# A change to a kernel

A Trainium2 kernel in raw Bass. Each change is traced through the code before it is run; then its result is given, and at the end why.

## The inputs

From the reference program:

~~~python
kernel_name = 'mk_gnn_ffn_d4_gnn_r8_af9ec4'
~~~

The reference program's inputs, by name, type and shape:

~~~text
x: float32 [384, 512]
src: int32 [6144]
dst: int32 [6144]
L0_gnn_Wv: float32 [512, 512]
L0_gnn_bv: float32 [512]
L0_gnn_Ww: float32 [1024, 1024]
L0_gnn_bw: float32 [1024]
L0_gnn_Wa: float32 [128, 1]
L0_gnn_ba: float32 [1]
L0_gnn_gamma: float32 [512]
L0_gnn_beta: float32 [512]
L1_gnn_W0: float32 [512, 512]
L1_gnn_b0: float32 [512]
L1_gnn_W1: float32 [512, 512]
L1_gnn_b1: float32 [512]
L1_gnn_W2: float32 [512, 512]
L1_gnn_b2: float32 [512]
L1_gnn_gn_weight: float32 [512]
L1_gnn_gn_bias: float32 [512]
L1_gnn_gn_mean_scale: float32 [512]
L1_ffn_w_up: float32 [256, 512]
L1_ffn_w_down: float32 [512, 256]
L2_gnn_W: float32 [512, 512]
L2_gnn_b: float32 [512]
L2_ffn_w_gating: float32 [512, 6]
L2_ffn_gamma: float32 [512]
L2_ffn_w1: float32 [6, 512, 256]
L2_ffn_w2: float32 [6, 256, 512]
L3_gnn_W_self: float32 [512, 512]
L3_gnn_W_neigh: float32 [512, 512]
L3_gnn_bias: float32 [512]
L3_gnn_gamma: float32 [512]
L3_gnn_beta: float32 [512]
L3_ffn_gate_w: float32 [64, 512]
L3_ffn_gate_b: float32 [64]
L3_ffn_w1: float32 [64, 512, 256]
L3_ffn_w3: float32 [64, 512, 256]
L3_ffn_w2: float32 [64, 256, 512]
~~~

## The kernel

This version passes the check below. Parts that the changes do not touch are left out, as marked.

~~~python
from contextlib import ExitStack
import concourse.bass as bass
from concourse import mybir
N = 384
D = 512
E = 6144
P = 128
NT = N // P
KD = D // P
ET = E // P
H = 8
HD = D // H
HW = 2 * HD
HV = HD + 1
# ... lines 15 to 17 left out
G3, TOPG, K3 = 8, 4, 8
ROUTED_SCALE = 2.5
LN_EPS = 1e-5
EPS = 1e-5
NEG = -3.0e38
NEG_FLOOR = -1.0e37
# ... lines 24 to 32 stand in the diff
NPAIR = (E3 + NOV) // 2
NOH = 4
NSM = 3
NXG = 4
f32 = mybir.dt.float32
bf16 = mybir.dt.bfloat16
# ... lines 39 to 48 left out
def build(nc, a, out):
    ctx = ExitStack()
    with ctx:
# ... lines 52 to 54 left out
        def S(name):
            if name not in sems:
                sems[name] = ctx.enter_context(nc.semaphore(name))
            return sems[name]
        tab_src = nc.dram_tensor("tab_src", (N, ROW), f32, kind="Internal").ap()
        tab_dst = nc.dram_tensor("tab_dst", (N, ROW), f32, kind="Internal").ap()
        score = nc.dram_tensor("score", (N * N, H), f32, kind="Internal").ap()
        tok_tab = nc.dram_tensor("tok_tab", (N, D), f32, kind="Internal").ap()
        slot_tab = nc.dram_tensor("slot_tab", (N * E3, 4), i32, kind="Internal").ap()
        pick_out = nc.dram_tensor("pick_out", (N * K3, D), f32, kind="Internal").ap()
        R1 = sb("R1", 18432)
        R2 = sb("R2", 18688)
        WK = R1[:, 15360:18432]
        x_s = sb("x_s", NT * D)
        xn_s = sb("xn_s", NT * D)
# ... lines 70 to 72 left out
        rows = sb("rows", 4 * D)
        cols = sb("cols", 28)
        gateb = sb("gateb", E3)
        ident = sb("ident", P)
        ident16 = sb("ident16", 2 * P, f16)
        identb = sb("identb", P, bf16)
        onesb = sb("onesb", P, bf16)
        before_s = sb("before_s", 2 * P)
        ones, tri = before_s[:, 0:P], before_s[:, P:2 * P]
# ... lines 82 to 88 left out
        e_i = sb("e_i", 3 * ET, i32)
        e_f = sb("e_f", 4 * ET)
        e_h = sb("e_h", 2 * ET, f16)
        w_e = sb("w_e", ET * H)
# ... lines 93 to 96 left out
        sm = sb("sm", 1536)
# ... lines 98 to 100 left out
        xT = xT_s[:, :].rearrange("p (k n) -> p k n", k=KD)
        cnt = cnt_s[:, :].rearrange("p (t n) -> p t n", t=NT)
        cntI = cntI_s[:, :].rearrange("p (t n) -> p t n", t=NT)
        src_i, dst_i, row_i = (e_i[:, j * ET:(j + 1) * ET] for j in range(3))
        src_f, dst_f, key_f, dup_f = (e_f[:, j * ET:(j + 1) * ET] for j in range(4))
        src_h, dst_h = e_h[:, 0:ET], e_h[:, ET:2 * ET]
        w_e3 = w_e[:, :].rearrange("p (t h) -> p t h", h=H)
        rec4 = rec[:, :].rearrange("p (t k c) -> p t k c", t=NT, k=K3)
        def r1(o, n, **kw):
# ... lines 110 to 121 stand in the diff
        pT = [xT_s[:, 512 * j:512 * j + 512] for j in range(3)] + [r1(10240 + 512 * j, 512) for j in range(15)]
        wbuf = [r1(3072 * j, 3072) for j in range(5)] + [R2[:, 7680 + 3072 * j:10752 + 3072 * j] for j in range(3)]
        w13 = [w[:, 0:2048].rearrange("p (k n) -> p k n", k=KD) for w in wbuf]
        w2e = [w[:, 2048:3072].rearrange("p (c n) -> p c n", c=2) for w in wbuf]
        L1W = R2[:, 0:6144].rearrange("p (l k n) -> p l k n", l=3, k=KD)
        F2W2 = R2[:, 0:6144].rearrange("p (e c n) -> p e c n", e=E2, c=2)
        F2W1 = R2[:, 6144:12288].rearrange("p (e k n) -> p e k n", e=E2, k=KD)
        L2W = R2[:, 12288:14336].rearrange("p (k n) -> p k n", k=KD)
        L3S = R2[:, 14336:16384].rearrange("p (k n) -> p k n", k=KD)
        L3N = R2[:, 16384:18432].rearrange("p (k n) -> p k n", k=KD)
        gateW = R2[:, 18432:18688].rearrange("p (k n) -> p k n", k=KD)
        B0 = 6144
        V = [R2[:, o:o + H * HV].rearrange("p (h c) -> p h c", c=HV) for o in (B0, B0 + H * HV, B0 + 5120)]
        wu = R2[:, B0 + 1536:B0 + 2560]
        wd = R2[:, B0 + 2560:B0 + 3584]
        bvr = R2[:, B0 + 3584:B0 + 4096]
        g0r = R2[:, B0 + 4096:B0 + 4608]
        b0r = R2[:, B0 + 4608:B0 + 5120]
# ... lines 140 to 145 stand in the diff
        yr = R2[:, 4096:5632].rearrange("p (t d) -> p t d", t=NT)
        xws = WK[:, 0:1536].rearrange("p (t d) -> p t d", t=NT)
        gT = WK[:, 1536:3072].rearrange("p (k n) -> p k n", k=KD)
        y6 = R2[:, 12288:13824].rearrange("p (t d) -> p t d", t=NT)
        ye7 = R2[:, 4096:5632].rearrange("p (t d) -> p t d", t=NT)
        hid = [WK[:, 768 * j:768 * j + 768].rearrange("p (c n) -> p c n", c=2) for j in range(2)]
        xg = [R2[:, D * j:D * j + D] for j in range(NXG)]
        xeT = [R2[:, 2048 + D * j:2048 + D * j + D].rearrange("p (k n) -> p k n", k=KD) for j in range(2)]
        act = [R2[:, 3072 + F3 * j:3072 + F3 * j + F3] for j in range(2)]
        hmid = [R2[:, 3584 + F3 * j:3584 + F3 * j + F3] for j in range(2)]
        hT = [R2[:, 4096 + F3 * j:4096 + F3 * j + F3].rearrange("p (c n) -> p c n", c=2) for j in range(2)]
        y_part = [[R2[:, 4608 + 768 * j + 256 * c:4864 + 768 * j + 256 * c].bitcast(bf16) for c in range(3)] for j in range(2)]
        y_left = R2[:, 6144:6656]
        spread = [R2[:, 6656 + N // 2 * j:6656 + N // 2 * (j + 1)].bitcast(bf16) for j in range(NSM)]
        rest_y, rest_oh = R2[:, 4608:5120], R2[:, 5120:5120 + N]
        slot_oh = [R2[:, 16896 + N * j:16896 + N * j + N].rearrange("p (t n) -> p t n", t=NT) for j in range(NOH)]
        b2r, b3r, g3r, be3r = (rows[:, D * j:D * j + D] for j in range(4))
# ... lines 163 to 196 left out
        pb = [ctx.enter_context(nc.psum_tensor(f"bank{j}", [P, 512], f32)) for j in range(8)]
# ... lines 198 to 201 left out
        def V_(name, n):
            if name not in small:
                small[name] = sm[:, used[0]:used[0] + n]
                used[0] += n
                assert used[0] <= 1536
            return small[name]
        xin, srcd, dstd = a["x"], a["src"], a["dst"]
        tiles = "(t p) d -> p t d"
        chunks = "(k p) n -> p k n"
        def rest(eng, one_expert, before=None, after=None):
# ... lines 212 to 220 left out
                    after()
        block = ctx.enter_context(nc.Block())
        @block.sync
        def _(sp):
            sp.dma_start(x3, xin.rearrange(tiles, p=P)).then_inc(S("x_loaded"), 16)
# ... lines 226 to 245 stand in the diff
            slots = slot_tab.rearrange("(s p e) c -> s p (e c)", s=NT, p=P)
            for q in range(NT):
                sp.dma_start(slots[q], slot0[:, :]).then_inc(S("slots_filled"), 16)
            sp.wait_ge(S("V_ready"), NT)
            for j in range(2):
                sp.wait_ge(S(f"scores_stored{j}"), 8 * ET)
            for i in range(NT):
                sp.dma_start(mt[i], score[N * P * i:N * P * (i + 1), :].rearrange("(p n) h -> p n h", p=P)).then_inc(S(f"read_back{i}"), 16)
            for j, name in enumerate(("L2_b", "L3_bias", "L3_gamma", "L3_beta")):
                sp.dma_start(rows[:, D * j:D * j + D], a[name].partition_broadcast(P)).then_inc(S("rows_loaded"), 16)
            sp.dma_start(gateb[:, :], a["L3_gate_b"].partition_broadcast(P)).then_inc(S("rows_loaded"), 16)
            sp.dma_start(wg, a["L2_w_gating"].rearrange(chunks, p=P)).then_inc(S("weights_loaded"), 16)
            sp.dma_start(cols[:, :], a["fcols"]).then_inc(S("rows_loaded"), 16)
            sp.dma_start(L2W, a["L2_W"].rearrange(chunks, p=P)).then_inc(S("weights_loaded"), 16)
            sp.dma_start(L3S, a["L3_self"].rearrange(chunks, p=P)).then_inc(S("weights_loaded"), 16)
            sp.dma_start(L3N, a["L3_neigh"].rearrange(chunks, p=P)).then_inc(S("weights_loaded"), 16)
            sp.dma_start(gateW, a["L3_gate_w"].rearrange(chunks, p=P)).then_inc(S("weights_loaded"), 16)
            sp.wait_ge(S("x_ready"), NT * 0 + NT)
            for l in range(3):
                sp.dma_start(L1W[:, l], a[f"L1_W{l}"].rearrange(chunks, p=P)).then_inc(S(f"L1W{l}_loaded"), 16)
# ... lines 266 to 284 left out
            for e in range(E3, E3 + NOV):
                over_e = sp.value_load(over_id[0:1, e - E3:e - E3 + 1], min_val=0, max_val=E3 - 1)
                sp.wait_ge(S("y_psum"), (e - NWB) // 2 + 1)
                sp.dma_start(wbuf[e % NWB], a["L3_w"][bass.ds(over_e, 1)].rearrange("e p n -> p (e n)")).then_inc(S(f"expert_w{e % NWB}"), 16)
            def load_rest(sp, s, e, nth_):
                sp.wait_ge(S("rest_turn"), nth_)
                sp.dma_start(rest_rec[:, :], slot_tab.rearrange("(s p e) c -> s p e c", s=NT, p=P)[s, :, bass.ds(e, 1), :]).then_inc(S("rest_loaded"), 16)
                sp.dma_start(wbuf[0], a["L3_w"][bass.ds(e, 1)].rearrange("e p n -> p (e n)")).then_inc(S("rest_loaded"), 16)
# ... lines 293 to 298 left out
        def _(pool):
# ... lines 300 to 305 left out
            step(pool.memset(ident[:, :], 0.0))
            step(pool.affine_select(out=ident[:, :], in_=ident[:, :], compare_op=ALU.not_equal, fill=1.0, base=0,
                                    pattern=[[-1, P]], channel_multiplier=1))
            step(pool.memset(ones[:, :], 1.0))
            step(pool.affine_select(out=tri[:, :], in_=ones[:, :], compare_op=ALU.is_gt, fill=0.0, base=0,
                                    pattern=[[-1, P]], channel_multiplier=1))
            step(pool.affine_select(out=trib[:, :], in_=ones[:, :], compare_op=ALU.is_gt, fill=0.0, base=0,
                                    pattern=[[1, P]], channel_multiplier=-1))
            step(pool.tensor_copy(identb[:, :], ident[:, :]))
            step(pool.tensor_copy(onesb[:, :], ones[:, :]))
# ... lines 316 to 320 left out
            step(pool.affine_select(out=t8, in_=t8, compare_op=ALU.is_gt, fill=0.0, base=0,
                                    pattern=[[1, G3], [-1, G3]], channel_multiplier=0))
            s4 = slot0[:, :].rearrange("p (e c) -> p e c", c=4)
            for c, value in enumerate((N, N * K3, 0, 0)):
                pool.memset(s4[:, :, c], value).then_inc(S("no_token_ready"), 1)
            step(pool.memset(rec[:, :], 0))
            step(pool.iota(iota_m[:, :], pattern=[[1, N]], base=-N, channel_multiplier=0, **imprecise))
            step(pool.iota(tok_w4[:, :, :, 0], pattern=[[P, NT], [0, E3]], base=-N, channel_multiplier=1, **imprecise))
            step(pool.iota(over_tw4[:, :, :, 0], pattern=[[P, NT], [0, NOV]], base=-N, channel_multiplier=1, **imprecise))
# ... lines 330 to 350 stand in the diff
                    pool.wait_ge(S("rows_added"), t - NGD + 1)
                pool.indirect_dma_start(out=gd[j], out_offset=None, in_=tab_dst[:, :],
                                        in_offset=bass.IndirectOffsetOnAxis(ap=dst_i[:, t:t + 1], axis=0)).then_inc(S(f"edge_rows{j}"), 16)
            def scatter_score(t):
                pool.wait_ge(S("w_ready"), t + 1)
                if t >= 2:
                    pool.wait_ge(S(f"scores_stored{t % 2}"), 16 * (t // 2))
# ... lines 358 to 375 stand in the diff
            for j, w in enumerate((wu, wd)):
                q = wq[:, 1024 * j:1024 * j + 1024]
                step(pool.tensor_scalar(q, w, half_sc[:, j:j + 1], None, ALU.is_gt))
                step(pool.tensor_scalar(w, w, half_sc[:, 2 + j:3 + j], None, ALU.is_lt))
                pool.tensor_tensor(out=q, in0=q, in1=w, op=ALU.subtract).then_inc(S("wq_ready"), 1)
# ... lines 381 to 388 left out
            def gather_tokens(i):
# ... lines 390 to 393 left out
                pool.indirect_dma_start(out=xg[j], out_offset=None, in_=tok_tab[:, :],
                                        in_offset=bass.IndirectOffsetOnAxis(ap=slot_tok[:, i:i + 1], axis=0),
# ... lines 396 to 400 left out
            def scatter_records():
                pool.wait_ge(S("slots_filled"), 16 * NT)
                for t in range(NT):
                    pool.wait_ge(S("picks_ready"), t + 1)
                    for k in range(K3):
                        c = t * K3 + k
                        pool.indirect_dma_start(out=slot_tab[:, :], out_offset=bass.IndirectOffsetOnAxis(ap=pick_row[:, c:c + 1], axis=0),
                                                in_=rec4[:, t, k, :], in_offset=None, bounds_check=N * E3 - 1,
# ... lines 409 to 412 left out
            def move_rest(pool, s, e, nth_):
                pool.wait_ge(S("rest_loaded"), nth_ * 32)
                hold(0)
                pool.indirect_dma_start(out=xg[0], out_offset=None, in_=tok_tab[:, :],
                                        in_offset=bass.IndirectOffsetOnAxis(ap=rest_rec[:, 0:1], axis=0),
# ... lines 418 to 422 left out
        def _(pe):
            def transposes(norm, t, src=xn3):
                pe.wait_ge(S("xn_ready"), nth(norm, t + 1))
                for k in range(KD):
                    last = pe.transpose(pb[t][:, P * k:P * k + P], src[:, t, P * k:P * k + P], ident[:, :])
                return last
            def project(t, bank, lhsT, rhs, cols_=slice(0, 512), chunks_=range(KD)):
                for k in chunks_:
                    last = pe.matmul(pb[bank][:, cols_], lhsT[:, k, P * t:P * t + P], rhs[:, k, :],
                                     start=(k == chunks_[0]), stop=(k == chunks_[-1]))
                return last
# ... lines 434 to 436 left out
            for t in range(NT):
# ... lines 438 to 440 left out
                for half in range(2):
                    if t:
                        pe.wait_ge(S("src_half_ready"), 2 * (t - 1) + half + 1)
                    project(t, 3 + half, xT, Ww[:, 0:4, D * half:D * half + D]).then_inc(S("src_rows_psum"), 1)
            pe.wait_ge(S("Ww_loaded_dst"), 32)
            for t in range(NT):
                for half in range(2):
                    if t:
                        pe.wait_ge(S("dst_half_ready"), 2 * (t - 1) + half + 1)
                    project(t, (5, 0)[half], xT, Ww[:, 4:8, D * half:D * half + D]).then_inc(S("dst_rows_psum"), 1)
# ... lines 451 to 478 stand in the diff
            for s in range(NT):
# ... lines 480 to 486 stand in the diff
                    u = 2 * (NT * i + c) + half
                    if u >= 2:
                        pe.wait_ge(S("probs_ready"), u - 1)
                    for j in range(4):
                        last = pe.transpose(pb[u % 2][:, P * j:P * j + P], mt[i][:, P * c:P * c + P, 4 * half + j], ident[:, :])
                    last.then_inc(S("scoresT_psum"), 1)
            def attend(i, c):
# ... lines 494 to 496 left out
                for h in range(H):
                    last = pe.matmul(pb[2 + 2 * i + h // 4][:, HV * (h % 4):HV * (h % 4) + HV], pT[2 * (NT * i + c) + h // 4][:, P * (h % 4):P * (h % 4) + P],
                                     V[c][:, h, :], start=(c == 0 and h % 4 == 0), stop=(c == NT - 1), skip_group_check=True)
# ... lines 500 to 509 left out
            for l in range(3):
                pe.wait_ge(S(f"L1W{l}_loaded"), 16)
                if l == 0:
                    for t in range(NT):
                        pe.wait_ge(S("xT_ready"), nth("3", t + 1))
                        project(t, 3 + t, xT, L1W[:, l]).then_inc(S("hw_psum"), 1)
                else:
                    for k in range(KD):
                        pe.wait_ge(S("hT_ready"), KD * (l - 1) + k + 1)
                        for t in range(NT):
                            last = pe.matmul(pb[3 + t][:, :], xT[:, k, P * t:P * t + P], L1W[:, l, k, :], start=(k == 0), stop=(k == KD - 1))
# ... lines 521 to 528 left out
            for k in range(KD):
                pe.wait_ge(S("hT_ready"), 2 * KD + k + 1)
                for t in range(NT):
                    last = pe.transpose(pb[3 + t][:, P * k:P * k + P], xT[:, k, P * t:P * t + P], ident[:, :])
# ... lines 533 to 561 left out
            for t in range(NT):
                pe.wait_ge(S("xT_ready"), nth("5", t + 1))
                project(t, 3 + t, xT, L2W).then_inc(S("hw5_psum"), 1)
# ... lines 565 to 575 left out
            for t in range(NT):
                pe.wait_ge(S("xT_ready"), nth("6", t + 1))
                for k in range(KD):
                    last = pe.matmul(pb[6][:, 8 * t:8 * t + E2], xT[:, k, P * t:P * t + P], wg[:, k, :], start=(k == 0), stop=(k == KD - 1))
# ... lines 580 to 584 left out
            def hidden6(e):
                for c in range(2):
# ... lines 587 to 589 left out
                    for k in range(KD):
                        last = pe.matmul(pb[j % 3][:, 0:N], F2W1[:, e, k, P * c:P * c + P], xT[:, k, :], start=(k == 0), stop=(k == KD - 1))
# ... lines 592 to 615 left out
            for t in range(NT):
                for k in range(KD):
                    pe.matmul(pb[t][:, :], xT[:, k, P * t:P * t + P], L3S[:, k, :], start=(k == 0), stop=False)
# ... lines 619 to 627 left out
            for t in range(NT):
                pe.wait_ge(S("xT_ready"), nth("8", t + 1))
                for k in range(KD):
                    last = pe.matmul(pb[3][:, E3 * t:E3 * t + E3], xT[:, k, P * t:P * t + P], gateW[:, k, :], start=(k == 0), stop=(k == KD - 1))
# ... lines 632 to 640 left out
            def find_slots(i):
# ... lines 642 to 647 left out
                for h in range(2):
                    e = 2 * i + h
                    for t in range(NT):
                        own = tok_w4[:, t, e, :] if e < E3 else over_tw4[:, t, e - E3, :]
                        last = pe.matmul(pb[6][halves[h], o:o + 2], slot_oh[i % NOH][:, t, halves[h]], own, start=(t == 0), stop=(t == NT - 1))
                last.then_inc(S("slots_psum"), 1)
            def transpose_tokens(i):
# ... lines 655 to 657 left out
                for k in range(KD):
                    last = pe.transpose(pb[3][:, P * k:P * k + P], xg[i % NXG][:, P * k:P * k + P], ident[:, :])
# ... lines 660 to 670 left out
            def transpose_hidden(i):
# ... lines 672 to 675 left out
                for c in range(2):
                    last = pe.transpose(pb[6][:, P * c:P * c + P], hmid[i % 2][:, P * c:P * c + P], ident[:, :])
# ... lines 678 to 712 left out
            def multiply_rest(pe, s, e, nth_):
                pe.wait_ge(S("rest_gathered"), nth_ * 16)
                for k in range(KD):
                    last = pe.transpose(pb[3][:, P * k:P * k + P], xg[0][:, P * k:P * k + P], ident[:, :])
# ... lines 717 to 722 left out
                for c in range(2):
                    last = pe.transpose(pb[6][:, P * c:P * c + P], hmid[0][:, P * c:P * c + P], ident[:, :])
# ... lines 725 to 736 left out
        def _(act_):
            def copy_T(norm, t):
                act_.wait_ge(S("xT_psum"), nth(norm, t + 1))
                act_.activation(xT[:, :, P * t:P * t + P], pb[t][:, :].rearrange("p (k n) -> p k n", k=KD), ACT.Copy).then_inc(S("xT_ready"), 1)
# ... lines 741 to 753 left out
                    roots((V_("rstd", 3)[:, t:t + 1], V_("mv", 6)[:, 2 * t + 1:2 * t + 2], LN_EPS))
            row_roots()
            for t in range(NT):
                copy_T("1", t)
            for t in range(NT):
# ... lines 759 to 769 stand in the diff
            for t in range(NT):
                act_.wait_ge(S("ymin_ready"), t + 1)
                act_.activation(ye[:, t], ye[:, t], ACT.Exp).then_inc(S("yexp_ready"), 1)
            dv = V_("dis", 3), V_("dinv", 3), dinv_bc[:, :]
            roots(*((v, v, 1.0) for v in dv))
# ... lines 775 to 779 left out
            for l in range(3):
                act_.wait_ge(S("hw_psum"), NT * l + 2)
                act_.activation(xws[:, 1, :], pb[4][:, :], ACT.Copy, scale=V_("dinv", 3)[:, 1:2]).then_inc(S("hw_ready"), 1)
                for k in range(KD):
                    act_.wait_ge(S("scaled_ready"), KD * l + k + 1)
                    act_.activation(gT[:, k, :], gT[:, k, :], ACT.Relu, bias=bcol[l][:, k:k + 1],
                                    accum_out=V_("gsum", 4)[:, k:k + 1]).then_inc(S("relu_ready"), 1)
                    act_.wait_ge(S("shift_ready"), KD * l + k + 1)
                    act_.activation(sq_scr[:, :], gT[:, k, :], ACT.Square, bias=V_("nshift", 4)[:, k:k + 1],
                                    accum_out=V_("gsq", 4)[:, k:k + 1]).then_inc(S("square_ready"), 1)
# ... lines 790 to 793 left out
            for t in range(NT):
                act_.wait_ge(S("xqT_psum"), t + 1)
                act_.activation(xqT[:, :, P * t:P * t + P], pbh[t][:, 0:512].rearrange("p (k n) -> p k n", k=KD), ACT.Copy).then_inc(S("xqT_ready"), 1)
            for t in range(NT):
                act_.wait_ge(S("hqT_psum"), t + 1)
                act_.activation(hqT[:, :, P * t:P * t + P], pbh[t][:, 0:256].rearrange("p (k n) -> p k n", k=2), ACT.Copy).then_inc(S("hqT_ready"), 1)
# ... lines 800 to 806 left out
            for t in (0, 2):
                act_.wait_ge(S("xT_psum"), nth("6b", t + 1))
                act_.wait_ge(S("gate6_psum"), 1)
                for k in range(KD):
                    last = act_.activation(xT[:, k, P * t:P * t + P], pb[t][:, P * k:P * k + P], ACT.Copy, scale=bcol[6][:, k:k + 1])
                last.then_inc(S("xT_ready"), 1)
            act_.wait_ge(S("raw6_ready"), 1)
            for t in range(NT):
                act_.activation(V_("ex6", 24)[:, 8 * t:8 * t + E2], V_("raw6", 24)[:, 8 * t:8 * t + E2], ACT.Exp,
                                bias=V_("nm6", 3)[:, t:t + 1], accum_out=V_("es6", 3)[:, t:t + 1]).then_inc(S("ex6_ready"), 1)
# ... lines 817 to 832 left out
            def copy_hT(i):
# ... lines 834 to 836 left out
                act_.activation(hT[i % 2], pb[6][:, 0:F3].rearrange("p (c n) -> p c n", c=2), ACT.Copy).then_inc(S("hT8_ready"), 1)
# ... lines 838 to 842 left out
            def evacuate(i):
# ... lines 844 to 846 left out
                act_.activation(y_part[i % 2][0], pb[7][:, :], ACT.Copy, scale=slot_f[:, 2 * i + 1:2 * i + 2]).then_inc(S("y_high_ready"), 1)
                act_.wait_ge(S("y_left_ready"), i + 1)
                act_.activation(y_part[i % 2][1], y_left, ACT.Copy).then_inc(S("y_mid_ready"), 1)
# ... lines 850 to 856 left out
            def evacuate_rest(act_, s, e, nth_):
                act_.wait_ge(S("rest_psum"), nth_ * 4 - 3)
                act_.activation(xeT[0], pb[3][:, :].rearrange("p (k n) -> p k n", k=KD), ACT.Copy).then_inc(S("rest_evacuated"), 1)
# ... lines 860 to 862 left out
                act_.activation(hT[0], pb[6][:, 0:F3].rearrange("p (c n) -> p c n", c=2), ACT.Copy).then_inc(S("rest_evacuated"), 1)
                act_.wait_ge(S("rest_psum"), nth_ * 4)
                act_.activation(rest_y, pb[7][:, :], ACT.Copy).then_inc(S("rest_evacuated"), 1)
            rest(act_, evacuate_rest)
        @block.vector
        def _(dve):
            issued = [0]
            def go(ins):
                issued[0] += 1
                return ins.then_inc(S("dve_step"), 1)
            def settle():
                dve.wait_ge(S("dve_step"), issued[0])
            def one(ins):
                go(ins)
                settle()
            def bc(ap, shape):
                return ap.to_broadcast(shape)
            ts, tt, stt = dve.tensor_scalar, dve.tensor_tensor, dve.scalar_tensor_tensor
# ... lines 881 to 884 left out
            def roots(ins):
                asked[0] += 1
                ins.then_inc(S("root_asked"), 1)
                settle()
# ... lines 889 to 896 left out
            def scaled_norm(y, scr, gamma, produce):
                for t in range(NT):
                    produce(t)
                    settle()
# ... lines 901 to 903 left out
                    go(stt(scr[:, t, :], y[:, t, :], mv[:, t, 0:1], gamma, ALU.subtract, ALU.mult))
                dve.wait_ge(S("root_ready"), asked[0])
                go(dve.reciprocal(rstd, rstd))
            def add_norm(scr):
                def add(t):
                    settle_but(0)
                    stt(x3[:, t, :], scr[:, t, :], rstd[:, t:t + 1], x3[:, t, :], ALU.mult, ALU.add).then_inc(S("x_ready"), 1)
                return add
            def layernorm(src, dst, norm=None, produce=None, produced=None):
# ... lines 913 to 935 left out
                if norm is None:
                    settle()
# ... lines 938 to 942 left out
            go(dve.tensor_copy(src_f, src_i))
            go(dve.tensor_copy(dst_f, dst_i))
            go(dve.tensor_copy(src_h, src_i))
            go(dve.tensor_copy(dst_h, dst_i))
            settle()
            one(stt(key_f, src_f, float(N), dst_f, ALU.mult, ALU.add))
            dve.wait_ge(S("consts_ready"), 1)
            go(ts(ident16[:, 0:P], ident[:, :], float(N), None, ALU.mult))
            dve.tensor_copy(ident16[:, P:2 * P], ident[:, :]).then_inc(S("dve_step"), 1)
# ... lines 952 to 961 stand in the diff
            def linear_part(row, half, ready, bias=None):
                own, o = lsc[:, D * half:D * half + D].rearrange(heads, h=H // 2), 2 * D + H // 2 * half
                share = row[:, o:o + H // 2]
                one(tt(own, row[:, D * half:D * half + D].rearrange(heads, h=H // 2), waL3, ALU.mult))
                if bias is None:
                    ins = dve.tensor_reduce(share, own, AX, ALU.add)
                else:
                    one(dve.tensor_reduce(share, own, AX, ALU.add))
                    ins = ts(share, share, bias, None, ALU.add)
                ins.then_inc(ready, 1)
            for t in range(NT):
                for half in range(2):
# ... lines 974 to 1037 stand in the diff
            settle()
            go(dve.tensor_copy(cntI_s[:, :], cnt_s[:, :]))
            outdeg = V_("outdeg", 3)
            go(dve.tensor_reduce(outdeg, cnt, AX, ALU.add))
            settle()
            for s in range(NT):
                go(tt(cntI[:, s, P * s:P * s + P], cntI[:, s, P * s:P * s + P], ident[:, :], ALU.add))
            settle()
            dve.engine_nop().then_inc(S("cnt_ready"), 1)
            for t in range(NT):
                go(ts(xn3[:, t, :], xn3[:, t, :], 1.0, None, ALU.subtract))
                go(tt(x3[:, t, :], x3[:, t, :], b0r, ALU.add))
            nmax = V_("nmax", 24)
            dis, dinv, wsc, half_sc = V_("dis", 3), V_("dinv", 3), V_("wsc", 2), V_("half_sc", 4)
            def row_max(i):
                dve.wait_ge(S(f"read_back{i}"), 16)
                m = nmax[:, H * i:H * i + H]
# ... lines 1055 to 1057 left out
                one(dve.tensor_reduce(m, half_max[:, 0:192].rearrange("p (n h) -> p h n", h=H), AX, ALU.max))
                one(ts(m, m, NEG_FLOOR, -1.0, ALU.max, ALU.mult))
                for c in range(NT):
                    part = mt[i][:, P * c:P * c + P, :]
                    tt(part, part, bc(m[:, None, :], [P, P, H]), ALU.add).then_inc(S("shifted_ready"), 1)
# ... lines 1063 to 1069 left out
            go(ts(wsc, pb[6][:, 8:10], 1.0 / (D * F1), EPS, ALU.mult, ALU.max))
            settle()
# ... lines 1072 to 1076 left out
            for t in range(NT):
                dve.wait_ge(S("attended_psum"), t + 1)
                own = [pb[2 + 2 * t + j][:, 0:4 * HV].rearrange("p (h c) -> p h c", c=HV) for j in range(2)]
                for j in range(2):
                    go(ts(rs[:, H * t + 4 * j:H * t + 4 * j + 4], own[j][:, :, HD], 1e-30, None, ALU.max))
                settle()
                one(dve.reciprocal(rs[:, H * t:H * t + H], rs[:, H * t:H * t + H]))
                for j in range(2):
                    go(tt(y0[:, t, 256 * j:256 * j + 256].rearrange("p (h c) -> p h c", c=HD), own[j][:, :, 0:HD],
                          bc(rs[:, H * t + 4 * j:H * t + 4 * j + 4, None], [P, 4, HD]), ALU.mult))
                settle()
                ts(ye[:, t, :], y0[:, t, :], 0.0, None, ALU.min).then_inc(S("ymin_ready"), 1)
                go(stt(yr[:, t, :], y0[:, t, :], 0.0, xn3[:, t, :], ALU.max, ALU.add))
# ... lines 1090 to 1092 left out
            scaled_norm(y0, yr, g0r, elu)
# ... lines 1094 to 1098 left out
            for t in range(NT):
                go(stt(first[:, t, :], xn3[:, t, 64:112], 0.5, fall48[:, :], ALU.is_gt, ALU.mult))
            settle()
# ... lines 1102 to 1104 left out
            one(stt(idx, far, 0.0, idx, ALU.is_gt, ALU.mult))
# ... lines 1106 to 1121 left out
            settle()
# ... lines 1123 to 1125 left out
            settle()
# ... lines 1127 to 1130 left out
            settle()
# ... lines 1132 to 1134 left out
            settle()
            go(tt(res, leftf, rightf, ALU.add))
            go(ts(amp, amp, 2.0, None, ALU.mult))
            settle()
# ... lines 1139 to 1141 left out
            settle()
# ... lines 1143 to 1145 left out
            settle()
            for t in range(NT):
                for o, nib in ((0, rlo), (16, rhi)):
                    go(ts(first[:, t, o:o + 16], iota64[:, 0:16], nib[:, t:t + 1], amp[:, t:t + 1], ALU.is_equal, ALU.mult))
            settle()
# ... lines 1151 to 1159 left out
            def shift(l, k):
                dve.wait_ge(S("relu_ready"), KD * l + k + 1)
                stt(nshift[:, k:k + 1], gsum[:, k:k + 1], -1.0 / N, bcol[5][:, k:k + 1], ALU.mult, ALU.mult).then_inc(S("shift_ready"), 1)
            def graph_norm(l, k):
# ... lines 1164 to 1167 left out
                one(stt(add, nshift[:, k:k + 1], m, bcol[4][:, k:k + 1], ALU.mult, ALU.add))
                ts(xT[:, k, :], gT[:, k, :], m, add, ALU.mult, ALU.add).then_inc(S("hT_ready"), 1)
# ... lines 1170 to 1186 left out
            def quantise(v3, m, scale, q3, top_ready, f):
# ... lines 1188 to 1193 left out
                settle()
                for t in range(NT):
                    go(ts(v3[:, t, :], v3[:, t, :], ROUND, 127.0, ALU.subtract, ALU.min))
                settle()
                for t in range(NT):
                    ts(q3[:, t, :], v3[:, t, :], -128.0, None, ALU.max).then_inc(top_ready, 1)
            quantise(xn3, amax, xsc, xq, S("xq_ready"), D)
# ... lines 1201 to 1205 left out
            settle()
# ... lines 1207 to 1215 left out
            def add_bit_linear(t):
                dve.wait_ge(S("down_bit_psum"), t + 1)
                stt(x3[:, t, :], pb[3 + t][:, :], isc[:, t:t + 1], x3[:, t, :], ALU.mult, ALU.add).then_inc(S("x_ready"), 1)
# ... lines 1219 to 1229 left out
            for k in range(KD):
# ... lines 1231 to 1233 left out
                ins = ts(xT[:, k, P:2 * P], pb[1][:, P * k:P * k + P], bcol[6][:, k:k + 1], None, ALU.mult)
# ... lines 1235 to 1244 left out
            for t in range(NT):
# ... lines 1246 to 1254 left out
                settle()
                one(ts(gm6[:, 8 * t:8 * t + 8], iota64[:, 0:8], idx[:, t:t + 1], den6[:, t:t + 1], ALU.is_equal, ALU.mult))
            def add_expert6(e, t):
# ... lines 1258 to 1261 left out
                stt(x3[:, t, :], pb[(3, 4, 5, 7)[j % 4]][:, :], gm6[:, 8 * t + e:8 * t + e + 1], x3[:, t, :],
# ... lines 1263 to 1288 left out
            other, own = bc(g3[:, :, None, :], [P, NT, G3, G3]), bc(g3[:, :, :, None], [P, NT, G3, G3])
# ... lines 1290 to 1324 left out
            def onehots(i):
                if i >= NOH:
                    dve.wait_ge(S("slots_psum"), i - NOH + 1)
                for h in range(2):
                    e = 2 * i + h
                    for t in range(NT):
                        if e < E3:
                            ts(slot_oh[i % NOH][:, t, CAP * h:CAP * h + CAP], iota_h[:, 1:CAP + 1], place1[:, t, e:e + 1], None, ALU.is_equal).then_inc(S("slot_onehot"), 1)
                        else:
                            ts(slot_oh[i % NOH][:, t, CAP * h:CAP * h + CAP], iota_h[:, CAP + 1:2 * CAP + 1], over_place3[:, t, e - E3:e - E3 + 1], None, ALU.is_equal).then_inc(S("slot_onehot"), 1)
# ... lines 1335 to 1349 left out
            def spread_slots(i):
# ... lines 1351 to 1353 left out
                ts(spread[i % NSM], iota_m[:, :], slot_f[:, 2 * i:2 * i + 1], None, ALU.is_equal).then_inc(S("spread_ready"), 1)
            def split_result(i):
# ... lines 1356 to 1358 left out
                stt(y_left, pb[7][:, :], slot_f[:, 2 * i + 1:2 * i + 2], y_part[i % 2][0], ALU.mult, ALU.subtract).then_inc(S("y_left_ready"), 1)
# ... lines 1360 to 1441 left out
            def gate_rest(dve, s, e, nth_):
# ... lines 1443 to 1445 left out
                ts(rest_oh, iota_h[:, 0:N], rest_tok, rest_rec[:, 2:3].bitcast(f32), ALU.is_equal, ALU.mult).then_inc(S("rest_spread"), 1)
# ... lines 1447 to 1484 left out
~~~

## The check

Each version is built for the chip and then run in the instruction-level simulator with its race detector on. The run must end, and the outputs must be finite and agree with the reference within bounds. A version can fail by a data race, a semaphore race, a deadlock, NaN or inf, wrong values, a read of memory that it has not written, or a refusal by the build. The simulator fills memory that was never written with NaN and refuses most reads of bytes that still belong to an earlier tile.

## Change 1, to the kernel above

~~~diff
--- before.py
+++ after.py
@@ -24,9 +24,11 @@
 ROUND = 1.5 * 2.0 ** 23
 SLOPE = 0.01
 ROW = 2 * D + H
-NGF = 13
+NGS = 13
+NGA = 9
 NGD = 6
-V_FROM = 4
+KEYS = 3
+Z_BANK = (3, 4, 5, 7)
 NWB = 8
 CAP = 64
 NOV = 8
@@ -110,12 +112,14 @@
             return R1[:, o:o + n]
         Ww = r1(0, 8192).rearrange("p (c n) -> p c n", c=8)
         Wv = r1(8192, 2048).rearrange("p (k n) -> p k n", k=KD)
-        dup_s = R2[:, 1024:1536].bitcast(bf16)
-        prod = [R2[:, 1536:2560], r1(ROW * NGD, 1024)]
-        lsc = prod[0]
-        ab = [R2[:, 2560 + ROW * j:2560 + ROW * j + ROW] for j in range(NT)]
+        dup_s = R2[:, 1024:1408].bitcast(bf16)
+        reluT = [R2[:, 1536:2048], R2[:, 2048:2560], r1(ROW * NGD, 512), r1(ROW * NGD + 512, 512)]
+        lsc = R2[:, 1536:2560]
         ga = [r1(10240 + ROW * j, ROW) for j in range(7)] + [R2[:, 12288 + ROW * j:12288 + ROW * j + ROW] for j in range(6)]
         gd = [r1(ROW * j, ROW) for j in range(NGD)]
+        ab = [R2[:, 2560 + ROW * j:2560 + ROW * j + ROW] for j in range(NT)]
+        ab_dst = ga[NGA:NGA + NT]
+        fill_s = ga[NGS - 1]
         mt = [r1(3072 * j, 3072).rearrange("p (n h) -> p n h", h=H) for j in range(NT)]
         mtf = [r1(3072 * j, 3072) for j in range(NT)]
         half_max = R2[:, 1024:2560]
@@ -140,6 +144,7 @@
         bwr = R2[:, B0 + 5120:B0 + 6144]
         oh = R2[:, 0:768].bitcast(bf16).rearrange("p (b s n) -> p b s n", b=2, s=2)
         war = R2[:, 768:896]
+        wa = R2[:, 897:898]
         bar = R2[:, 896:897]
         y0 = R2[:, 1024:2560].rearrange("p (t d) -> p t d", t=NT)
         ye = R2[:, 2560:4096].rearrange("p (t d) -> p t d", t=NT)
@@ -226,20 +231,23 @@
             sp.dma_start(src_i, srcd.rearrange("(p t) -> p t", p=P)).then_inc(S("edges_loaded"), 16)
             sp.dma_start(dst_i, dstd.rearrange("(p t) -> p t", p=P)).then_inc(S("edges_loaded"), 16)
             ww = a["L0_Ww"].rearrange("(c p) n -> p c n", p=P)
+            sp.dma_start(wa, a["L0_Wa"].rearrange("(p o) -> p o", o=1)).then_inc(S("rows0_loaded"), 16)
             for row, name in ((war, "L0_Wa"), (bar, "L0_ba")):
                 sp.dma_start(row, a[name].partition_broadcast(P)).then_inc(S("rows0_loaded"), 16)
             sp.dma_start(Ww[:, 0:4, :], ww[:, 0:4, :]).then_inc(S("Ww_loaded_src"), 16)
             sp.dma_start(Ww[:, 4:8, :], ww[:, 4:8, :]).then_inc(S("Ww_loaded_dst"), 16)
             sp.dma_start(bwr, a["L0_bw"].partition_broadcast(P)).then_inc(S("Ww_loaded_dst"), 16)
+            sp.dma_start(Wv, a["L0_Wv"].rearrange(chunks, p=P)).then_inc(S("Wv_loaded"), 16)
+            sp.dma_start(bvr, a["L0_bv"].partition_broadcast(P)).then_inc(S("Wv_loaded"), 16)
             for t in range(NT):
                 sp.wait_ge(S("src_rows_ready"), 2 * t + 2)
                 sp.dma_start(tab_src[P * t:P * t + P, :], ab[t]).then_inc(S("src_rows_stored"), 16)
             for t in range(NT):
                 sp.wait_ge(S("dst_rows_ready"), 2 * t + 2)
-                sp.dma_start(tab_dst[P * t:P * t + P, :], ab[t]).then_inc(S("dst_rows_stored"), 16)
-            sp.dma_start(Wv, a["L0_Wv"].rearrange(chunks, p=P)).then_inc(S("Wv_loaded"), 16)
-            for row, name in ((bvr, "L0_bv"), (g0r, "L0_gamma"), (b0r, "L0_beta")):
-                sp.dma_start(row, a[name].partition_broadcast(P)).then_inc(S("Wv_loaded"), 16)
+                sp.dma_start(tab_dst[P * t:P * t + P, :], ab_dst[t]).then_inc(S("dst_rows_stored"), 16)
+            sp.wait_ge(S("w_ready"), 10)
+            for row, name in ((g0r, "L0_gamma"), (b0r, "L0_beta")):
+                sp.dma_start(row, a[name].partition_broadcast(P)).then_inc(S("bit_w_loaded"), 16)
             sp.dma_start(wu.rearrange("p (k n) -> p k n", k=KD), a["L1_wu"].rearrange(chunks, p=P)).then_inc(S("bit_w_loaded"), 16)
             sp.dma_start(wd.rearrange("p (k n) -> p k n", k=2), a["L1_wd"].rearrange(chunks, p=P)).then_inc(S("bit_w_loaded"), 16)
             sp.wait_ge(S("no_token_ready"), 5)
@@ -330,21 +338,22 @@
             step(pool.memset(V_("zero", 1), 0.0))
             step(pool.iota(rec4[:, :, :, 0], pattern=[[P, NT], [0, K3]], base=0, channel_multiplier=1))
             pool.iota(rec4[:, :, :, 1], pattern=[[P * K3, NT], [1, K3]], base=0, channel_multiplier=K3).then_inc(S("consts_ready"), 1)
-            pool.memset(ga[NGF - 1], NEG).then_inc(S("no_token_ready"), 1)
+            pool.memset(fill_s, NEG).then_inc(S("no_token_ready"), 1)
             pool.wait_ge(S("no_token_ready"), 5)
             fill = score.rearrange("n h -> (n h)").rearrange("(q p c) -> q p c", p=P, c=1024)
             for q in range(9):
-                pool.dma_start(fill[q], ga[NGF - 1][:, 0:1024]).then_inc(S("score_filled"), 16)
+                pool.dma_start(fill[q], fill_s[:, 0:1024]).then_inc(S("score_filled"), 16)
             pool.wait_ge(S("edge_idx_ready"), 1)
             pool.wait_ge(S("src_rows_stored"), 16 * NT)
             def gather_src(t):
-                j = t % NGF
-                if t == NGF - 1:
+                j = t % NGS
+                if t == NGS - 1:
                     pool.wait_ge(S("score_filled"), 16 * 9)
-                if t >= NGF:
-                    pool.wait_ge(S("rows_added"), t - NGD + 1)
+                if t >= NGS:
+                    pool.wait_ge(S("zT_psum"), 2 * (t - NGS) + 2)
+                landed = "first_src_rows" if t < NGA else "next_src_rows" if t < NGS else f"edge_rows{t % NGD}"
                 pool.indirect_dma_start(out=ga[j], out_offset=None, in_=tab_src[:, :],
-                                        in_offset=bass.IndirectOffsetOnAxis(ap=src_i[:, t:t + 1], axis=0)).then_inc(S("first_src_rows") if t < NGF else S(f"edge_rows{t % NGD}"), 16)
+                                        in_offset=bass.IndirectOffsetOnAxis(ap=src_i[:, t:t + 1], axis=0)).then_inc(S(landed), 16)
             def gather_dst(t):
                 j = t % NGD
                 if t >= NGD:
@@ -358,18 +367,21 @@
                 pool.indirect_dma_start(out=score[:, :], out_offset=bass.IndirectOffsetOnAxis(ap=row_i[:, t:t + 1], axis=0),
                                         in_=w_e3[:, t, :], in_offset=None, bounds_check=N * N - 1,
                                         oob_is_err=False).then_inc(S(f"scores_stored{t % 2}"), 16)
-            for t in range(NGF):
+            for t in range(NGA):
                 gather_src(t)
             pool.wait_ge(S("dst_rows_stored"), 16 * NT)
             for t in range(4):
                 gather_dst(t)
             for t in range(ET):
-                if t >= 1:
-                    scatter_score(t - 1)
+                if t >= 2:
+                    scatter_score(t - 2)
                 if t + 4 < ET:
                     gather_dst(t + 4)
-                if NGF <= t + 4 < ET:
+                if t < NGS - NGA:
+                    gather_src(t + NGA)
+                if NGS <= t + 4 < ET:
                     gather_src(t + 4)
+            scatter_score(ET - 2)
             scatter_score(ET - 1)
             pool.wait_ge(S("half_sc_ready"), 1)
             half_sc = V_("half_sc", 4)
@@ -451,28 +463,56 @@
             pe.wait_ge(S("edge_idx_ready"), 1)
             pe.wait_ge(S("src_half_ready"), 2 * NT)
             pe.wait_ge(S("dst_half_ready"), 2 * NT)
+            pe.wait_ge(S("Wv_loaded"), 32)
+            for t in range(NT):
+                project(t, 3 + t, xT, Wv).then_inc(S("V_psum"), 1)
+            def edge_keys(g):
+                if g:
+                    pe.wait_ge(S("dup_used"), g)
+                for j in range(KEYS + 1):
+                    e = KEYS * g + j - 1
+                    if e < 0:
+                        continue
+                    o = pb[6][:, P * j:P * j + P]
+                    pe.matmul(o, src_h[:, e:e + 1].to_broadcast([P, P]), ident16[:, 0:P], start=True, stop=False)
+                    last = pe.matmul(o, dst_h[:, e:e + 1].to_broadcast([P, P]), ident16[:, P:2 * P], start=False, stop=True)
+                last.then_inc(S("key_psum"), 1)
+            def transpose_rows(t):
+                pe.wait_ge(S("rows_added"), t + 1)
+                for half in range(2):
+                    u = 2 * t + half
+                    if t >= 2:
+                        pe.wait_ge(S("edge_relu_ready"), u - 3)
+                        if half:
+                            pe.wait_ge(S("w_ready"), t - 1)
+                    for j in range(4):
+                        o = D * half + P * j
+                        last = pe.transpose(pb[Z_BANK[u % 4]][:, P * j:P * j + P], ga[t % NGS][:, o:o + P], ident[:, :])
+                    last.then_inc(S("zT_psum"), 1)
+            def sum_heads(t):
+                pe.wait_ge(S("edge_relu_ready"), 2 * t + 2)
+                for h in range(H):
+                    last = pe.matmul(pb[Z_BANK[(2 * t + 1) % 4]][:, h:h + 1], reluT[(2 * t + h // 4) % 4][:, P * (h % 4):P * (h % 4) + P], wa,
+                                     start=True, stop=True)
+                last.then_inc(S("sums_psum"), 1)
+            edge_keys(0)
+            pe.wait_ge(S("V_ready"), NT)
+            pe.wait_ge(S("wa_ready"), 1)
             for e in range(ET):
-                if e % 4 == 0:
-                    g = e // 4
-                    if g >= 2:
-                        pe.wait_ge(S("dup_used"), g)
-                    for j in range(4):
-                        o = pb[6 + g % 2][:, P * j:P * j + P]
-                        pe.matmul(o, src_h[:, e + j:e + j + 1].to_broadcast([P, P]), ident16[:, 0:P], start=True, stop=False)
-                        last = pe.matmul(o, dst_h[:, e + j:e + j + 1].to_broadcast([P, P]), ident16[:, P:2 * P], start=False, stop=True)
-                    last.then_inc(S("key_psum"), 1)
-                if e % 4 == 2 and V_FROM <= e // 4 < V_FROM + NT:
-                    v = e // 4 - V_FROM
-                    if v == 0:
-                        pe.wait_ge(S("Wv_loaded"), 64)
-                    project(v, 3 + v, xT, Wv).then_inc(S("V_psum"), 1)
+                transpose_rows(e)
                 pe.wait_ge(S("onehot_ready"), e + 1)
                 for s in range(NT):
                     last = pe.matmul(pb[s][:, 0:N], oh[:, e % 2, 0, P * s:P * s + P], oh[:, e % 2, 1, :],
                                      start=(e == 0), stop=(e == ET - 1))
                 last.then_inc(S("onehot_used"), 1)
+                if e % KEYS == 1 and e // KEYS + 1 < ET // KEYS:
+                    edge_keys(e // KEYS + 1)
+                if e:
+                    sum_heads(e - 1)
+            sum_heads(ET - 1)
             pe.wait_ge(S("cnt_ready"), 1)
-            pe.wait_ge(S("dup_used"), 12)
+            pe.wait_ge(S("dup_used"), ET // KEYS)
+            pe.wait_ge(S("w_ready"), ET)
             for t in range(NT):
                 for s in range(NT):
                     pe.matmul(pb[6][:, t:t + 1], cnt[:, s, P * t:P * t + P], ones[:, 0:1], start=(s == 0), stop=(s == NT - 1))
@@ -480,7 +520,6 @@
                 pe.matmul(pb[7][:, 0:N], ones[:, :], cnt[:, s, :], start=(s == 0), stop=(s == NT - 1))
             pe.wait_ge(S("bit_abs_ready"), 2)
             pe.matmul(pb[6][:, 8:10], ones[:, :], V_("wabs", 2), start=True, stop=True).then_inc(S("deg_psum"), 1)
-            pe.wait_ge(S("V_ready"), NT)
             def transpose_scores(i, c):
                 pe.wait_ge(S("shifted_ready"), NT * i + c + 1)
                 for half in range(2):
@@ -759,11 +798,11 @@
                 for half in range(2):
                     act_.wait_ge(S("src_rows_psum"), 2 * t + half + 1)
                     act_.activation(ab[t][:, D * half:D * half + D], pb[3 + half][:, :], ACT.Copy).then_inc(S("src_half_ready"), 1)
-            for t in range(ET):
-                act_.wait_ge(S("prod_ready"), t + 1)
-                for h in range(H):
-                    own = prod[t % 2][:, P * h:P * h + P]
-                    act_.activation(own, own, ACT.Copy, accum_out=w_e3[:, t, h:h + 1]).then_inc(S("heads_summed"), 1)
+            for u in range(2 * ET):
+                act_.wait_ge(S("zT_psum"), u + 1)
+                if u >= 4:
+                    act_.wait_ge(S("sums_psum"), u // 2 - 1)
+                act_.activation(reluT[u % 4], pb[Z_BANK[u % 4]][:, :], ACT.Relu).then_inc(S("edge_relu_ready"), 1)
             for u in range(2 * NT * NT):
                 act_.wait_ge(S("scoresT_psum"), u + 1)
                 act_.activation(pT[u], pb[u % 2][:, :], ACT.Exp).then_inc(S("probs_ready"), 1)
@@ -952,10 +991,10 @@
             issued[0] += 1
             settle()
             dve.engine_nop().then_inc(S("edge_idx_ready"), 1)
-            dve.wait_ge(S("rows0_loaded"), 32)
-            waL, waR = V_("waL", P), V_("waR", P)
+            dve.wait_ge(S("rows0_loaded"), 48)
+            waL = V_("waL", P)
             go(ts(waL, war, SLOPE, None, ALU.mult))
-            go(ts(waR, war, 1.0 - SLOPE, None, ALU.mult))
+            ts(wa, wa, 1.0 - SLOPE, None, ALU.mult).then_inc(S("wa_ready"), 1)
             settle()
             heads = "p (h c) -> p h c"
             waL3 = bc(waL[:, None, :], [P, H // 2, P])
@@ -974,64 +1013,54 @@
                     dve.wait_ge(S("src_half_ready"), 2 * t + half + 1)
                     linear_part(ab[t], half, S("src_rows_ready"))
             for t in range(NT):
-                dve.wait_ge(S("src_rows_stored"), 16 * NT)
                 dve.wait_ge(S("Ww_loaded_dst"), 32)
                 for half in range(2):
                     dve.wait_ge(S("dst_rows_psum"), 2 * t + half + 1)
-                    tt(ab[t][:, D * half:D * half + D], pb[(5, 0)[half]][:, :], bwr[:, D * half:D * half + D], ALU.add).then_inc(S("dst_half_ready"), 1)
+                    tt(ab_dst[t][:, D * half:D * half + D], pb[(5, 0)[half]][:, :], bwr[:, D * half:D * half + D], ALU.add).then_inc(S("dst_half_ready"), 1)
                     dve.wait_ge(S("dst_half_ready"), 2 * t + half + 1)
-                    linear_part(ab[t], half, S("dst_rows_ready"), bar)
+                    linear_part(ab_dst[t], half, S("dst_rows_ready"), bar)
+            dve.wait_ge(S("Wv_loaded"), 32)
+            for t in range(NT):
+                dve.wait_ge(S("V_psum"), t + 1)
+                go(dve.tensor_copy(V[t][:, :, HD], ones[:, 0:H]))
+                tt(V[t][:, :, 0:HD], pb[3 + t][:, :].rearrange(heads, h=H), bvr.rearrange(heads, h=H), ALU.add).then_inc(S("V_ready"), 1)
             dup_scr = dup_s
-            wabs, dup0_f = V_("wabs", 2), V_("dup0_f", ET // 4)
-            def add_linear(t):
-                dve.wait_ge(S("heads_summed"), H * (t + 1))
-                tt(w_e3[:, t, :], w_e3[:, t, :], ga[t % NGF][:, 2 * D:ROW], ALU.add).then_inc(S("w_ready"), 1)
+            wabs = V_("wabs", 2)
+            def store_sums(t):
+                dve.wait_ge(S("sums_psum"), t + 1)
+                tt(w_e3[:, t, :], pb[Z_BANK[(2 * t + 1) % 4]][:, 0:H], ga[t % NGS][:, 2 * D:ROW], ALU.add).then_inc(S("w_ready"), 1)
             for t in range(ET):
                 if t >= 2:
                     dve.wait_ge(S("onehot_used"), t - 1)
                 go(ts(oh[:, t % 2, 0, :], iota_h[:, :], src_f[:, t:t + 1], None, ALU.is_equal))
                 ts(oh[:, t % 2, 1, :], iota_h[:, :], dst_f[:, t:t + 1], None, ALU.is_equal).then_inc(S("onehot_ready"), 1)
                 settle()
-                if t % 4 == 0:
-                    g = t // 4
+                if t % KEYS == 0:
+                    g = t // KEYS
                     dve.wait_ge(S("key_psum"), g + 1)
-                    keys = pb[6 + g % 2]
-                    for j in range(4):
+                    for j in range(KEYS):
                         e = t + j
-                        lo = P * (j - 1) if j else 0
-                        go(stt(dup_scr[:, 256 * j:256 * j + P * (j + 1) - lo], keys[:, lo:P * (j + 1)], key_f[:, e:e + 1],
-                               before_s[:, 0:2 * P] if j else tri, ALU.is_equal, ALU.mult, accum_out=dup_f[:, e:e + 1]))
-                    if g:
-                        go(stt(dup_scr[:, P:2 * P], pb[7 - g % 2][:, 3 * P:4 * P], key_f[:, t:t + 1], ones,
-                               ALU.is_equal, ALU.mult, accum_out=dup0_f[:, g:g + 1]))
-                        settle()
-                        go(tt(dup_f[:, t:t + 1], dup_f[:, t:t + 1], dup0_f[:, g:g + 1], ALU.add))
+                        lo = P if e == 0 else 0
+                        go(stt(dup_scr[:, 256 * j + lo:256 * j + 256], pb[6][:, P * j + lo:P * j + 256], key_f[:, e:e + 1],
+                               before_s[:, lo:2 * P], ALU.is_equal, ALU.mult, accum_out=dup_f[:, e:e + 1]))
                     settle()
-                    stt(row_i[:, t:t + 4], dup_f[:, t:t + 4], 262144.0, key_f[:, t:t + 4], ALU.mult, ALU.add).then_inc(S("dup_used"), 1)
+                    stt(row_i[:, t:t + KEYS], dup_f[:, t:t + KEYS], 262144.0, key_f[:, t:t + KEYS], ALU.mult, ALU.add).then_inc(S("dup_used"), 1)
                     dve.wait_ge(S("dup_used"), g + 1)
-                if t % 4 == 3 and V_FROM <= t // 4 < V_FROM + NT:
-                    v = t // 4 - V_FROM
-                    dve.wait_ge(S("Wv_loaded"), 64)
-                    dve.wait_ge(S("V_psum"), v + 1)
-                    go(dve.tensor_copy(V[v][:, :, HD], ones[:, 0:H]))
-                    tt(V[v][:, :, 0:HD], pb[3 + v][:, :].rearrange(heads, h=H), bvr.rearrange(heads, h=H), ALU.add).then_inc(S("V_ready"), 1)
                 if t == 32:
-                    dve.wait_ge(S("bit_w_loaded"), 32)
+                    dve.wait_ge(S("bit_w_loaded"), 64)
                     dve.tensor_reduce(wabs[:, 0:1], wu, AX, ALU.add, apply_absolute_value=True).then_inc(S("bit_abs_ready"), 1)
                     dve.tensor_reduce(wabs[:, 1:2], wd, AX, ALU.add, apply_absolute_value=True).then_inc(S("bit_abs_ready"), 1)
-                j = t % NGF
+                j = t % NGS
                 if t == 0:
-                    dve.wait_ge(S("first_src_rows"), 16 * NGF)
-                dve.wait_ge(S(f"edge_rows{t % NGD}"), 16 * sum(1 if e < NGF else 2 for e in range(t % NGD, t + 1, NGD)))
+                    dve.wait_ge(S("first_src_rows"), 16 * NGA)
+                if t == NGA:
+                    dve.wait_ge(S("next_src_rows"), 16 * (NGS - NGA))
+                dve.wait_ge(S(f"edge_rows{t % NGD}"), 16 * sum(1 if e < NGS else 2 for e in range(t % NGD, t + 1, NGD)))
                 tt(ga[j], ga[j], gd[t % NGD], ALU.add).then_inc(S("rows_added"), 1)
-                dve.wait_ge(S("rows_added"), t + 1)
                 if t >= 2:
-                    dve.wait_ge(S("heads_summed"), H * (t - 1))
-                stt(prod[t % 2].rearrange(heads, h=H), ga[j][:, 0:2 * D].rearrange(heads, h=H), 0.0, bc(waR[:, None, :], [P, H, P]),
-                    ALU.max, ALU.mult).then_inc(S("prod_ready"), 1)
-                if t:
-                    add_linear(t - 1)
-            add_linear(ET - 1)
+                    store_sums(t - 2)
+            store_sums(ET - 2)
+            store_sums(ET - 1)
             dve.wait_ge(S("onehot_used"), ET)
             for s in range(NT):
                 go(dve.tensor_copy(cnt[:, s, :], pb[s][:, 0:N]))
~~~

### Trace

1. The diff, in order.
- Constants: NGF becomes NGS=13 with NGA=9; V_FROM goes; KEYS=3 and Z_BANK=(3,4,5,7) arrive.
- Buffers: dup_s shrinks to R2 1024:1408; prod becomes reluT[0..3]; ab_dst = ga[9:12]; fill_s = ga[12]; wa is R2 column 897.
- SP: wa is loaded; Wv and bvr load earlier; tab_dst is stored from ab_dst; g0r and b0r move to bit_w_loaded behind w_ready 10.
- Pool: the prologue issues 9 source gathers, not 13; the other four move into the loop; scatter lags by 2; slot reuse waits on zT_psum.
- PE: V projections come first; key groups of 3 go in bank 6; transposes of the summed rows and head sums use Z_BANK.
- ACT: Relu from PSUM into reluT. DVE: wa scaling, V, keys and store_sums.

2. Do the new buffers overlap live ones? ROW is 1032. reluT[2] and reluT[3] are R1 6192:7216, past gd (0:6192) and inside Ww. ACT writes them after `zT_psum`, and PE passed `dst_half_ready` 6 before any transpose, so Ww is dead. lsc shares R2 1536:2560 with reluT[0..1]; its last use feeds `dst_rows_ready`, which precedes the gathers and hence rows_added. V[2] at R2 11264 overlays bwr, but DVE has already waited for each `dst_half_ready`. ab_dst is R2 14352:17448, and Pool waits `dst_rows_stored` 48 before gathering into slot 9. fill_s at 17448:18480 is separate. These accesses are ordered.

3. Is wa legal and ready? `rows0_loaded` 48 covers three DMAs. DVE scales wa in place and increments wa_ready, on which PE waits. The matmul takes fp32 lhsT [128,128] and rhs [128,1] into one PSUM column. It gives (1-SLOPE) times the Relu sum for each head; columns 2D:ROW supply the linear share. The arithmetic matches the leaky form.

4. Key groups: for g=0, block 0 is skipped, and DVE reads from lo=P with tri. Edges 1 and 2 read 128:384 and 256:512. For g=1, block 0 holds edge 2. The scratch ends at 256*2+256=768 bf16, exactly dup_s. There are 16 groups. PE rewrites bank 6 only after `dup_used` g, which DVE increments after settle(). At e=1 PE issues group 1, which DVE needs at t=3; the last call is at e=43, for g=15. No gap appears.

5. Z banks: u=4 reuses bank 3 after edge_relu_ready 1. u=5 reuses bank 4 after edge_relu_ready 2 and w_ready 1, since the sums of t=0 lie there. sum_heads(0) writes bank 4 after edge_relu_ready 2. At e, sum_heads(e-1) uses bank (2e-1)%4, which differs from the two just transposed. ACT at u=4 waits sums_psum 1, so reluT[0] has been read; u=6 waits 2. After the loop, `w_ready` ET guards bank 7. Each `start=True` clears only bits, and each head's column is one complete matmul, so the earlier heads' data stays, by the Trainium skill's PSUM page.

6. Can these loops lock? At PE e=2, w_ready 1 comes from DVE t=2, which needs sums_psum 1 from PE e=1. DVE t=2 issues rows_added 3 before waiting. In the middle, store_sums(18) at DVE t=20 needs PE e=19, which needs only DVE t=19 and earlier. At the end, store_sums(46) and (47) follow, and sum_heads(47) is issued after the PE loop. No cycle shows.

7. Does slot reuse harm the linear columns? gather_src(13) waits only zT_psum 2, while DVE reads ga[0][:, 1024:1032] in store_sums(0). Pool reaches that gather at t=9, after scatter_score(7) waited w_ready 8. The Pool queue order therefore supplies the missing guard; generally w_ready is at least T-5 where T-12 is needed.

8. Are edge_rows counts ambiguous? For residue 1, src 13 is issued after w_ready 8, which follows DVE t=9, past the wait for edge 7. dst(t+6) needs rows_added t+1. first_src_rows 144 and next_src_rows 64 are full totals. DVE t=9 needs gathers 9 to 12, issued at Pool t=0..3. All are met.

9. SP's new wait: w_ready 10 is reached without anything later on SP. bit_w_loaded 64 counts g0r, b0r, wu and wd, and DVE waits for it at t=32 before b0r is read. mt overlays gd, reluT and Wv, but both scores_stored totals imply that all sums are finished. The consumers of g0r follow on DVE.

10. Which wait orders the fill of score before the scatters? The fill is nine DMAs, `pool.dma_start(fill[q], fill_s[:, 0:1024]).then_inc(S("score_filled"), 16)`, covering 9*128*1024 = 1179648 elements, which is all of score (147456*8). The only printed wait is in gather_src: `if t == NGS - 1: pool.wait_ge(S("score_filled"), 16 * 9)`, that is, at index 12. Formerly the prologue ran gather_src(0..12), so this wait preceded every scatter.

11. The new prologue stops at index 8. Pool by hand:
- t=0: gather_dst(4), gather_src(9).
- t=1: gather_dst(5), gather_src(10).
- t=2: scatter_score(0), gather_dst(6), gather_src(11).
- t=3: scatter_score(1), gather_dst(7), then gather_src(12) with the wait.

So two scatters into score are issued before Pool has waited on score_filled.

12. Does another edge close it? scatter_score(0) prints `pool.wait_ge(S("w_ready"), t + 1)` and a scores_stored wait only for t>=2. Its lines run unbroken into the diff's context. w_ready 1 descends from the gathers, rows_added, transposes and sums; none waits on score_filled. `no_token_ready` 5 is the memset, before the fill. The SP waits concern other buffers.

13. Is the shared Pool queue enough? The Trainium skill's DMA page says two DMAs through the same engine are not ordered in their writes, and that the completion semaphore is the ordering available. The fill may then land NEG over a scattered score. In time the fill starts well before the rows are stored, so it has probably finished and values probably survive; the ordering is still absent. One doubt remains: scatters t and t+1 also overlap in flight, but those hit distinct in-bounds rows, whereas the fill covers every byte. If the detector credits queue order, nothing else found would fail.

14. Weighing: memory reuse, banks, counts and progress hold. The one fault is that scatters 0 and 1 write score unordered with the nine fill DMAs, on every schedule. The forecast is a DRAM data race, with a pass possible if same-queue DMAs count as ordered.

Verdict before the run: it fails with a data race (chance of passing: 33 in 100).

### Result

The version passed the check. It also gave the right result on a Trainium2 chip.

## Why change 1 passed

A near version read memory that it had not written, or went out of bounds:

~~~text
RuntimeError: Attempt to read data for sbuf tensor sm (id: 36) accessed memory that's uninitialized
~~~

From that version to this one:

~~~diff
--- before.py
+++ after.py
@@ -483,5 +483,5 @@
                     u = 2 * t + half
                     if t >= 2:
-                        pe.wait_ge(S("relu_ready"), u - 3)
+                        pe.wait_ge(S("edge_relu_ready"), u - 3)
                         if half:
                             pe.wait_ge(S("w_ready"), t - 1)
@@ -491,5 +491,5 @@
                     last.then_inc(S("zT_psum"), 1)
             def sum_heads(t):
-                pe.wait_ge(S("relu_ready"), 2 * t + 2)
+                pe.wait_ge(S("edge_relu_ready"), 2 * t + 2)
                 for h in range(H):
                     last = pe.matmul(pb[Z_BANK[(2 * t + 1) % 4]][:, h:h + 1], reluT[(2 * t + h // 4) % 4][:, P * (h % 4):P * (h % 4) + P], wa,
@@ -803,5 +803,5 @@
                 if u >= 4:
                     act_.wait_ge(S("sums_psum"), u // 2 - 1)
-                act_.activation(reluT[u % 4], pb[Z_BANK[u % 4]][:, :], ACT.Relu).then_inc(S("relu_ready"), 1)
+                act_.activation(reluT[u % 4], pb[Z_BANK[u % 4]][:, :], ACT.Relu).then_inc(S("edge_relu_ready"), 1)
             for u in range(2 * NT * NT):
                 act_.wait_ge(S("scoresT_psum"), u + 1)
~~~

ACT increments `edge_relu_ready` once per half row, `2 * ET` = 96 times. The later layers already use `relu_ready`: ACT increments it after the Relu with `accum_out=V_("gsum", 4)[:, k:k + 1]`, and DVE's `shift` waits `dve.wait_ge(S("relu_ready"), KD * l + k + 1)`, whose targets run from 1 to 12, before reading `gsum[:, k:k + 1]`. `S(name)` returns one semaphore per name, so only the new name keeps the two counts apart.

The near version counted the edge Relus on `relu_ready`. With 96 already on it, every wait in `shift` was met before any layer Relu ran. DVE could then read a `gsum` column that ACT had not written. `V_` cuts such columns from `sm`, the tensor in the message. The message does not name the instruction, so `shift` is the likely reader. The deciding rule comes from the code: a wait tests a value, whoever raised it.

The score fill also holds. Pool issues it before the nine source gathers. By the Trainium skill's DMA page, all 16 engines post a software-generated DMA's increment, and each increment lands only after that engine's earlier writes. DVE's `dve.wait_ge(S("first_src_rows"), 16 * NGA)` therefore puts the fill before `w_ready` 1 and scatter 0. Whether the race detector credits this or queue order is not shown.

The trace in hindsight. Steps 12 to 14 went wrong. Step 12 said of the path back from `w_ready` 1, "none waits on score_filled", and assumed that only that semaphore could order the fill. Step 13 took from the DMA page that two DMAs on one engine are unordered, but not the same page's rule that a completion increment lands after every earlier write from its engine. The path named in step 12 already holds the full `first_src_rows` total of 144, for gathers issued after the fill, so the fill has landed. The passing version has no fault there by that rule.

No step asked whether a new semaphore name was already in use. Step 5 counted `edge_relu_ready` without searching for another Relu count; the printed `shift` and the layer loop with `S("relu_ready")` show the neighbouring name and its targets of 1 to 12. The counts in steps 4 to 8 stand on recounting.

To carry over. When a change adds a counted semaphore in a kernel that makes semaphores by name, search every later use of that name, since leftover counts satisfy later waits. Before calling a fill and a scatter unordered, follow the scatter's waits back to any full DMA completion on the same queue and the same engines issued after the fill.
